# A change to a kernel

A Trainium2 kernel in raw Bass. Each change is traced through the code before it is run; then its result is given, and at the end why.

## The inputs

The reference program's inputs, by name, type and shape:

~~~text
x: float32 [4, 512, 512]
cond_2048: float32 [4, 512]
pos_BxS: int32 [4, 512]
mask_1x1xSxS_ff0: float32 [1, 1, 512, 512]
L0_cond_Wqkv: float32 [1536, 512]
L0_cond_q_bias: float32 [512]
L0_cond_v_bias: float32 [512]
L0_cond_scale_mul_log: float32 [1, 16, 1, 1]
L0_cond_Wproj: float32 [512, 512]
L0_cond_bproj: float32 [512]
L0_cond_Wada: float32 [3072, 512]
L0_cond_bada: float32 [3072]
L0_cond_Wfc1: float32 [2048, 512]
L0_cond_bfc1: float32 [2048]
L0_cond_Wfc2: float32 [512, 2048]
L0_cond_bfc2: float32 [512]
L1_cond_W_ada: float32 [1024, 512]
L1_cond_b_ada: float32 [1024]
L1_cond_Wq: float32 [512, 512]
L1_cond_Wkd: float32 [128, 512]
L1_cond_Wku: float32 [128, 128]
L1_cond_Wvu: float32 [128, 128]
L1_cond_Wo: float32 [512, 512]
L2_cond_ln1_w: float32 [512]
L2_cond_ln1_tw: float32 [512, 512]
L2_cond_ln2_w: float32 [512]
L2_cond_ln2_tw: float32 [512, 512]
L2_cond_Wq: float32 [512, 512]
L2_cond_Wk: float32 [64, 512]
L2_cond_Wv: float32 [64, 512]
L2_cond_Wo: float32 [512, 512]
L2_cond_Wg: float32 [2048, 512]
L2_cond_Wu: float32 [2048, 512]
L2_cond_Wd: float32 [512, 2048]
L3_cond_W1: float32 [8, 64, 256]
L3_cond_b1: float32 [8, 256]
L3_cond_W2: float32 [8, 256, 64]
L3_cond_b2: float32 [8, 64]
L3_cond_emb_W: float32 [512, 1024]
L3_cond_emb_b: float32 [1024]
L3_cond_ln_g: float32 [512]
L3_cond_ln_b: float32 [512]
L3_cond_out_W: float32 [512, 512]
L3_cond_out_b: float32 [512]
~~~

## The kernel

This version passes the check below. Parts that the changes do not touch are left out, as marked.

~~~python
from contextlib import ExitStack
import numpy as np
import concourse.bass as bass
from concourse import mybir
F32 = mybir.dt.float32
F32R = mybir.dt.float32r
I32 = mybir.dt.int32
ALU = mybir.AluOpType
ACT = mybir.ActivationFunctionType
AX = mybir.AxisListType
P = 128
B, T, C = 4, 512, 512
NT = T // P
NK = C // P
# ... lines 15 to 26 left out
class Scope:
    def __init__(self, nc, ctx, tag):
        self.nc, self.ctx, self.tag, self.sems = nc, ctx, tag, []
    def sb(self, name, shape, dt=F32):
        return self.ctx.enter_context(self.nc.sbuf_tensor(f"{self.tag}_{name}", shape, dt))
    def room(self, R, name, shape, offset, dt=F32):
        return self.at(name, shape, dt, R.W0 + offset)
    def at(self, name, shape, dt, offset):
        return self.nc.alloc_sbuf_tensor_at(f"{self.tag}_{name}", shape, dt, offset=offset)
    def ps(self, name, shape, dt=F32):
        return self.ctx.enter_context(self.nc.psum_tensor(f"{self.tag}_{name}", shape, dt))
    def sem(self, name):
        self.sems.append(self.ctx.enter_context(self.nc.semaphore(f"{self.tag}_{name}")))
# ... lines 40 to 73 left out
        mm = pe.matmul(ps[k * COLS:(k + 1) * COLS, 0:C], src[:, k, :], w[:, k, :], start=True, stop=True)
# ... lines 75 to 77 left out
        mm = pe.matmul(ps[:, m * B:(m + 1) * B], rows[:, m * P:(m + 1) * P], pick[:], start=True, stop=True)
# ... lines 79 to 87 left out
def inverse_deviations(v, R, i, first, last, eps, rms):
    part = slice(first, last)
    tiles = (R.rs4[:, 1, part], R.rs4[:, 0, part], R.rs4[:, 2, part], R.rs4[:, 3, part].bitcast(I32))
    if i == 0:
        v.drain()
        for n in range(first, last):
# ... lines 94 to 113 left out
GW = NK * 3 * P
QKV_AT = 4 * GW
def condition(nc, R, D, weights):
    with ExitStack() as ctx:
        S = Scope(nc, ctx, "cond")
# ... lines 119 to 123 left out
        stage = S.sb("stage", [P, NW, GW])
# ... lines 125 to 131 left out
        half = L2.D // 2
        pos = S.sb("pos", [P, B * NT], I32)
        posf = S.sb("posf", [P, B * NT])
        invf = S.sb("invf", [P, half])
        ang, trn = (S.sb(n, [P, B * NT, half]) for n in ("ang", "trn"))
        red, cosr = (S.room(R, n, [P, B * NT, half], a * KB) for n, a in (("red", 18), ("cosr", 20)))
        cosF = S.room(R, "cosF", [P, B * NT, 2 * half], 64 * KB)
        sinS = S.room(R, "sinS", [P, B * NT, 2 * half], 68 * KB)
# ... lines 140 to 142 left out
        ps = [S.ps(f"ps{i}", [P, 512]) for i in range(2)]
# ... lines 144 to 152 left out
        with nc.Block() as block:
            @block.sync
            def _(sp):
# ... lines 156 to 159 left out
                def chunk(i):
                    sp.dma_start(stage[:, i], D["l0a_w"][:, i * GW:(i + 1) * GW]).then_inc(chunk_in[i], 16)
# ... lines 162 to 192 left out
            def _(act):
# ... lines 194 to 198 left out
                def split_hi(i):
                    act.wait_ge(chunk_in[i], 16)
                    act.activation(wh[:, i * GW:(i + 1) * GW], stage[:, i, :], ACT.Copy).then_inc(chunk_hi, 1)
# ... lines 202 to 221 left out
                act.activation(sinS[:, :, half:], red[:], ACT.Sin).then_inc(tab_act, 1)
                act.wait_ge(tab_dve, 2)
                act.activation(cosF[:, :, 0:half], cosr[:], ACT.Sin).then_inc(tab_act, 1)
# ... lines 225 to 258 left out
            def _(v):
# ... lines 260 to 290 left out
                for i in range(NW):
                    v.wait_ge(chunk_hi, i + 1)
                    v.tensor_tensor(wl[:, i * GW:(i + 1) * GW], stage[:, i, :], f32(wh[:, i * GW:(i + 1) * GW]),
# ... lines 294 to 300 left out
                v.tensor_copy(cosF[:, :, half:], cosF[:, :, 0:half])
                v.tensor_scalar_mul(sinS[:, :, 0:half], sinS[:, :, half:], -1.0).then_inc(tab_done, 1)
# ... lines 303 to 308 left out
        self.tag, self.D, self.NG, self.nk, self.eps, self.rms = tag, D, NG, nk, eps, rms
# ... lines 310 to 337 left out
def attention(nc, R, D, L, scale_g, shift_g, nxt, fetched=()):
    U, NG, QW, KW, SW, NO = L.U, L.NG, L.QW, L.KW, L.SW, L.NO
# ... lines 340 to 342 left out
    NTILE = 4 * U
    LAG = 6
    AHEAD = 2 if L is L0 else 1
    NP = 8
    CL = 1
    PROJ0 = 0
    NORM0 = 7 if L is L0 else LAG + 1
    NORM_T = (0, 1, 3, 4) if L is L0 else (0, 1, 2, 3)
    VCP = max(LAG + 2, PROJ0 + NT + 3)
    GS = 4 * NT
    is0, is1, is2 = L is L0, L is L1, L is L2
    NS = 2 if is2 else 3
    VS = 2
    VALL = P if is1 else HD
    NSH = 2 if is0 else 1
    with ExitStack() as ctx:
        S = Scope(nc, ctx, L.tag)
# ... lines 360 to 362 left out
        elif is1:
# ... lines 364 to 379 left out
        raw = S.room(R, "raw", [P, NT, NR, QKW], 16 * KB) if is2 else S.sb("raw", [P, NT, NR, QKW])
# ... lines 381 to 388 left out
        V = S.sb("V", [P, VS, NT, L.VW])
        prob = S.sb("prob", [P, NP, T])
        tail_at = wl_at + 4 * WCOLS
        PT = S.sb("PT", [P, 4, T]) if is2 else S.room(R, "PT", [P, 4, T], tail_at)
        oTh = S.room(R, "oTh", [P, NK, T], tail_at + 8 * KB, F32R) if is1 else S.sb("oTh", [P, NK, T], F32R)
        oTl = S.sb("oTl", [P, NK, T], F32R)
        late = [S.at(f"late{i}", [P, NK * T], F32, nc.sbuf_base - (16 - 8 * i) * KB) for i in range(2)]
# ... lines 396 to 400 left out
        if is2:
            stage, = fetched
        elif is1:
# ... lines 404 to 425 left out
        if is1:
# ... lines 427 to 431 left out
            VF = S.sb("VF", [P, VS, 3, L.VW])
# ... lines 433 to 444 left out
        psA = [S.ps(f"psA{i}", [P, 512]) for i in range(2)]
# ... lines 446 to 455 left out
            S.sem(n) for n in ("pT_mm", "pT_done", "pv_done", "oh_done", "ol_done"))
        out_mm, out_done, g_in, xg_done = (S.sem(n) for n in ("out_mm", "out_done", "g_in", "xg_done"))
        ck_mm, ckh_done, ckl_done, v_mm, v_done = (
            S.sem(n) for n in ("ck_mm", "ckh_done", "ckl_done", "v_mm", "v_done"))
        chunks = split_chunks(WCOLS)
# ... lines 461 to 473 stand in the diff
        FETCHED = 2 if is2 else 0
        PIECES = [(3 * GW + o, GW // 2, 0, o) for o in (0, GW // 2)] + [(QKV_AT + o, C, 1, o) for o in range(0, NK * C, C)]
        PIECE_AT, NPIECES = 4, len(PIECES) if is0 else len(chunks)
# ... lines 477 to 483 stand in the diff
            return n - (NG - 2) * GS - NORM0
        def s_bank(n):
            n = n % NTILE
            return NS - 2 if n == NTILE - 1 and NTILE % NS else n % NS
        def since(n):
            return next(d for d in range(1, NTILE) if s_bank(n - d) == s_bank(n))
        def w3(w, off, n, k):
            return w[:, off + k * n:off + (k + 1) * n]
        def jobs(n, first, more):
# ... lines 493 to 504 stand in the diff
                    if 0 <= s - PROJ0 - NT < 2:
                        todo.append(("kv", NG, s - PROJ0 - NT))
                    if is1 and s - PROJ0 - NT == 2:
                        todo.append(("far", NG, 0))
            if is1 and first and n in MOD_AT:
                todo.append(("mod", 0, MOD_AT.index(n)))
            if is1 and first and n - 2 in MOD_AT:
                todo.append(("sum", 0, MOD_AT.index(n - 2)))
            if norm_step(n, more) in NORM_T:
# ... lines 514 to 521 stand in the diff
                if s >= GS - 4:
                    todo.append(("q", hg + 1, s - (GS - 4)))
                    if is0:
                        todo.append(("k", hg + 1, s - (GS - 4)))
# ... lines 526 to 541 stand in the diff
            for n, todo in enumerate(banked(first, more, not more)):
                m = n - LAG
                yield n, todo, before, None if (first and m < 0) or m > NTILE + CL else m
                before = todo
        with nc.Block() as block:
            @block.sync
            def _(sp):
# ... lines 549 to 551 left out
                elif is1:
# ... lines 553 to 560 left out
                if is0:
                    sp.dma_start(late[0][:, 0:GW], D["l0a_w"][:, 3 * GW:4 * GW]).then_inc(w_in[0], 16)
# ... lines 563 to 567 left out
                else:
                    for i, (o, n) in list(enumerate(chunks))[FETCHED:]:
# ... lines 570 to 572 left out
                if is1:
                    for n, g in enumerate(GROUPS):
# ... lines 575 to 577 left out
                if is0:
                    for b in range(B):
                        if b > 0:
                            sp.wait_ge(out_done, NT * b)
                        sp.dma_start(G[:], bcast_rows(D["gam_rows"][0, b])).then_inc(g_in, 16)
                        sp.dma_start(bG[:], bcast_rows(D["gam_rows"][1, b])).then_inc(g_in, 16)
                    sp.wait_ge(v_mm, 2 * NG * B)
# ... lines 585 to 590 left out
                else:
                    if is2:
# ... lines 593 to 595 left out
            def _(pe):
                freed = {0: [], 1: []}
# ... lines 598 to 602 left out
                def latent(bn, ps):
                    pe.wait_ge(hT_done, NT * (bn + 1))
                    for k in range(NK):
                        for i, (l, r) in enumerate(passes(wh, wl, hTh, hTl)):
                            mm = pe.matmul(ps[:], w3(l, o_kd, P, k), r[:, k, :], start=(k == 0 and i == 0),
                                           stop=(k == NK - 1 and i == 2))
                    mm.then_inc(ck_mm, 1)
                def product(ps, c0, n, t, cols):
                    for k in range(NK):
                        for i, (l, r) in enumerate(passes(hTh, hTl, wh, wl)):
                            mm = pe.matmul(ps[:, c0:c0 + n], l[:, k, t * P:(t + 1) * P], cols(r, k),
                                           start=(k == 0 and i == 0), stop=(k == NK - 1 and i == 2))
                    return mm
                def project(b, hg, t, ps):
# ... lines 617 to 621 left out
                    if is0:
                        mm = product(ps, 0, 256, t, lambda w, k: w3(w, hg % NG * GW, 384, k)[:, 0:256])
                    else:
                        mm = product(ps, 0, C, t, lambda w, k: w3(w, 0, WQ, k)[:, 0:C])
                    mm.then_inc(proj_done, 1)
                def project_kv(bn, i, ps):
                    for n, t in enumerate((2 * i, 2 * i + 1)):
                        if is1:
                            pe.wait_ge(ckl_done, bn + 1)
                            for m, (l, r) in enumerate(passes(ckh, ckl, wh, wl)):
                                mm = pe.matmul(ps[:, n * 256:(n + 1) * 256], l[:, t * P:(t + 1) * P],
                                               r[:, o_kv:o_kv + 256], start=(m == 0), stop=(m == 2))
                        else:
                            mm = product(ps, n * P, P, t, lambda w, k: w3(w, 0, WQ, k)[:, C:C + P])
                    mm.then_inc(proj_done, 1)
                def project_far(bn, ps):
                    pe.wait_ge(ckl_done, bn + 1)
                    for q in range(3):
                        for m, (l, r) in enumerate(passes(farh, farl, wh, wl)):
# ... lines 641 to 667 stand in the diff
                        freed[i] = [(hf_done, NT * bn - PRE + (x + 1))]
                    elif kind == "mod":
                        pe.wait_ge(wmod_in[x % 2], 16 * (x // 2 + 1))
                        if x == 0:
                            pe.wait_ge(c32_done, 1)
                        modulation_products(pe, c32, GROUPS[x], wmod[:, x % 2], psA[i]).then_inc(mod_mm, 1)
                        freed[i] = [(mod_rows, x + 1)]
                    elif kind == "sum":
                        pe.wait_ge(mod_rows, x + 1)
                        modulation_sums(pe, pick, rows, psA[i]).then_inc(mod_sum, 1)
                        freed[i] = [(mod_done, x + 1)]
                    elif kind == "ck":
                        latent(bn, psA[i])
                        freed[i] = [(ckl_done, bn + 1)]
                    elif kind == "proj":
                        project(b, hg, x, psA[i])
# ... lines 684 to 690 stand in the diff
                    elif kind == "far":
                        project_far(bn, psA[i])
                        freed[i] = [(raw_done, NRAW * (bn + 1))]
                    elif kind == "k":
                        if is0:
                            head_transposes(stack[:, :, x % SL, 1, :], psA[i], kT_mm)
                        else:
                            pe.wait_ge(kst_done, g + 1)
                            head_transposes(kst[:, :, x, :], psA[i], kT_mm)
                        freed[i] = [(kT_done, L.nks * g + (x + 1))]
                    elif kind == "q":
                        pe.wait_ge(st_done, 4 * g + (x + 1))
                        head_transposes(stack[:, :, x % SL, 0, :], psA[i], qT_mm)
# ... lines 704 to 710 stand in the diff
                    g = b * NG + hg
                    if qt == 0:
                        pe.wait_ge(qT_done, 4 * g + (j + 1))
                        if is0:
                            pe.wait_ge(kT_done, 4 * g + (j + 1))
                        elif j == 0:
                            pe.wait_ge(kT_done, L.nks * (g + 1))
                    if n >= since(n) or not first:
                        pe.wait_ge(min_done, b * NTILE + (n - since(n) + 1))
# ... lines 720 to 723 left out
                    elif is1:
# ... lines 725 to 730 left out
                def pT_copied(b, m):
                    return pT_done, NTILE * b + (m + 1)
                def transposes(b, m, first):
                    if not (first and m < 2):
                        pe.wait_ge(*pT_copied(b, m - 2))
                    pe.wait_ge(p_done, b * NTILE + (m + 1))
# ... lines 737 to 741 left out
                def weigh(b, u, first):
                    hg, qt = divmod(u % U, NT)
                    pe.wait_ge(*pT_copied(b, 4 * u + 3))
                    if qt == 0:
                        pe.wait_ge(v_done, (b * NG + (u // NT + 1)) * (2 if is0 else 1))
                    if qt == 0 and not (first and u == 0):
                        pe.wait_ge(oh_done, b * NG * NO + u // NT * NO)
                        pe.wait_ge(ol_done, b * NG * NO + u // NT * NO)
                    nk = L.parts[qt]
                    for c in range(nk):
                        for j in range(4):
                            o, row = divmod(j * HD, P)
                            v0 = j * HD if L.nk == 4 else 0
                            if is1 and c == 1:
                                v, rows = VF[0:FAR, hg % VS, qt - 1, :], FAR
                            else:
                                v, rows = V[:, hg % VS, qt if is1 else c, v0:v0 + HD], P
                            mm = pe.matmul(psO[o][row:row + HD, qt * P:(qt + 1) * P],
                                           v, PT[0:rows, j, c * P:(c + 1) * P],
                                           start=(c == 0), stop=(c == nk - 1))
                    mm.then_inc(pv_done, 1)
                def batch(b, first, more):
# ... lines 764 to 785 stand in the diff
                with pe.Fori(1, B - 1) as b:
                    batch(b, False, True)
                batch(B - 1, False, False)
            @block.scalar
            def _(act):
# ... lines 791 to 797 left out
                def raw_copy(b, hg, t, ps, start):
# ... lines 799 to 808 left out
                    else:
                        act.activation(raw[:, t, :, 0:QW], ps[:].rearrange("p (g w) -> p g w", w=QW), ACT.Copy,
                                       scale=0.125 if is2 else 1.0).then_inc(raw_done, 1)
                def kv_copy(b, hg, i, ps, start):
                    g = b * NG + hg
                    act.wait_ge(proj_done, NRAW * (b + (1 if hg == NG else 0)) + (NT + i + 1))
                    if not start and i == 0:
                        act.wait_ge(v_done, g)
# ... lines 817 to 840 left out
                def v_copy(b, hg):
# ... lines 842 to 844 left out
                    if is1:
                        act.activation(VF[0:FAR, hg % VS], farv[0:FAR, :, c0:c0 + HD], ACT.Copy)
                    act.activation(V[:, hg % VS], rawv[:, :, c0:c0 + HD], ACT.Copy).then_inc(v_done, 1)
                def run(job, i, b, bn, start=False):
                    kind, hg, x = job
                    g = b * NG + hg
                    if kind == "norm":
                        norm_evacuate(bn, x, psA[i])
                    elif kind == "mod":
                        act.wait_ge(mod_mm, x + 1)
                        if x > 0:
                            act.wait_ge(mod_sum, x)
                        act.activation(rows[:], psA[i][:], ACT.Copy).then_inc(mod_rows, 1)
                    elif kind == "ck":
                        act.wait_ge(ck_mm, bn + 1)
                        far_copy(farh, psA[i])
# ... lines 861 to 869 stand in the diff
                        kv_copy(b, hg, x, psA[i], start)
                    elif kind == "far":
                        act.wait_ge(proj_done, NRAW * (b + (1 if hg == NG else 0)) + NRAW)
                        act.activation(farv[0:FAR], psA[i][0:FAR, 0:3 * P].rearrange("p (q c) -> p q c", c=P),
                                       ACT.Copy).then_inc(raw_done, 1)
                    elif kind == "k":
                        slot = x if is0 else hg % 2 * L.nks + x
                        act.wait_ge(kT_mm, L.nks * g + (x + 1))
                        if is1:
                            k_copy(slot, psA[i]).then_inc(kT_done, 1)
                        else:
                            act.activation(kT[:, slot, :], psA[i][0:SW, :], ACT.Copy).then_inc(kT_done, 1)
                    elif kind == "q":
                        act.wait_ge(qT_mm, 4 * g + (x + 1))
                        act.activation(qT[:, x, :], psA[i][0:SW, :], ACT.Copy).then_inc(qT_done, 1)
                def exps(b, n):
                    w = L.width[n // 4 % NT]
                    act.wait_ge(min_done, b * NTILE + (n + 1))
# ... lines 888 to 891 left out
                def pT_copy(b, m, first):
                    u, j = divmod(m, 4)
# ... lines 894 to 896 left out
                    act.wait_ge(pT_mm, b * NTILE + (m + 1))
# ... lines 898 to 906 left out
                def batch(b, first, more):
                    for n, _, todo, m in steps(first, more):
                        copy = m is not None and m - CL < NTILE and not (first and m < CL)
                        if copy and (m - CL) % 4 > 0:
                            pT_copy(b, m - CL, first)
                        if n < NTILE:
                            exps(b, n)
                        if copy and (m - CL) % 4 == 0:
                            pT_copy(b, m - CL, first)
                        if is0 and first and 0 <= n - PIECE_AT < NPIECES:
                            o, w, i, at = PIECES[n - PIECE_AT]
# ... lines 918 to 920 left out
                            act.activation(wh[:, o:o + w], late[i][:, at:at + w], ACT.Copy).then_inc(w_hi, 1)
                        if is0 and first and n == GS + LAG + 1:
                            act.wait_ge(w_lo, NPIECES)
                        if n % GS == LAG + 1 and n <= NTILE + LAG + 1 and not (first and n == LAG + 1):
                            o_copy(b, n // GS - 1)
                        for job, i in todo:
                            run(job, i, b, b + 1)
                        if not is0 and n % GS == VCP and (n // GS < NG - 1 or more and n // GS == NG - 1):
                            v_copy(b, n // GS + 1)
                def split_hi(some):
                    for i in some:
                        o, n = chunks[i]
                        if i >= FETCHED:
                            act.wait_ge(w_in[i % 2], 16 * ((i - FETCHED) // 2 + 1))
# ... lines 935 to 946 stand in the diff
                with act.Fori(1, B - 1) as b:
                    batch(b, False, True)
                batch(B - 1, False, False)
                if NM:
                    act.wait_ge(pre_in, 16)
                    if is2:
# ... lines 953 to 956 left out
            @block.vector
            def _(v):
                def rows_of(b):
                    return 0 if beyond(b) else b * NT
                def tile_stats(n):
# ... lines 962 to 967 stand in the diff
                def norm_factors(b):
                    rms, gain, bias = ((nxt.rms, nxt.scale_g, nxt.shift_g) if beyond(b) else
                                       (L.rms, scale_g, shift_g))
                    at = 0 if beyond(b) else b
                    v.tensor_copy(rows_by[:, 0, :], R.rs4[:, 1, bass.ds(at * NT, NT)])
                    if not rms:
                        v.tensor_copy(rows_by[:, 1, :], R.mv[:, bass.ds(at * NT, NT), 0])
                    v.tensor_copy(mod[:, 0, :], R.M[:, gain, :, bass.ds(at, 1)].rearrange("p k o -> p (k o)"))
                    if not rms:
                        v.tensor_copy(mod[:, 1, :], R.M[:, bias, :, bass.ds(at, 1)].rearrange("p k o -> p (k o)"))
# ... lines 978 to 987 left out
                def norm_split(b, t, start=False):
                    tok = slice(t * P, (t + 1) * P)
                    hf = xn[:, t % XS, :].rearrange("p (k q) -> p k q", q=P)
                    if is0 and t == 0 and not start:
                        v.wait_ge(v_mm, 2 * NG * b)
# ... lines 993 to 1088 left out
                def run(job, i, b, bn, bo):
                    kind, hg, x = job
                    g = b * NG + hg
                    if kind == "sum":
                        v.wait_ge(mod_sum, x + 1)
                        modulation_bias(v, R, GROUPS[x], psA[i]).then_inc(mod_done, 1)
                        if GROUPS[x] == L3_SHIFT:
                            gain, bias = (R.gb[:, n, :, None].to_broadcast([P, NK, B]) for n in range(2))
                            v.drain()
                            v.tensor_tensor(shift[:], R.M[:, L3_SCALE], bias, ALU.mult)
                            v.drain()
                            v.tensor_tensor(R.M[:, L3_SHIFT], R.M[:, L3_SHIFT], shift[:], ALU.add)
                            v.tensor_tensor(R.M[:, L3_SCALE], R.M[:, L3_SCALE], gain, ALU.mult)
                    elif kind == "ck":
                        v.wait_ge(ckh_done, bn + 1)
                        far3 = psA[i][:, HALFB:HALFB + 3 * P].rearrange("p (q c) -> p q c", c=P)[:, :, 0:HALFB]
                        glob = psA[i][:, None, 0:NG_KEYS * HALFB:HALFB].to_broadcast([P, 3, NG_KEYS])
# ... lines 1106 to 1113 stand in the diff
                    v.wait_ge(s_done, b * NTILE + (n + 1))
                    if not (first and n < NP):
                        v.wait_ge(pT_mm, b * NTILE + (n - NP + 1))
                    other = mask[:, qt, 0:w] if L.masked else R.zero[:, 0:1].to_broadcast([P, w])
                    v.memset(beat[:, n % NP:n % NP + 1], 0.0)
# ... lines 1119 to 1121 left out
                def inverse_sums(b, u):
                    v.wait_ge(exp_done, b * NTILE + (4 * u + 4))
# ... lines 1124 to 1132 left out
                def residual(bo, t, ps):
                    v.wait_ge(out_mm, NT * bo + (t + 1))
                    x = R.X[:, bo * NT + t, :]
                    if is0:
                        if t == 0:
                            v.wait_ge(xg_done, bo + 1)
                        v.tensor_tensor(xn[:, t % XS, :], ps[:], G[:], ALU.mult)
                        v.drain()
                        v.tensor_tensor(x, x, xn[:, t % XS, :], ALU.add).then_inc(out_done, 1)
                    else:
                        v.tensor_tensor(x, ps[:], x, ALU.add).then_inc(out_done, 1)
                def prepare(b, s, hg):
# ... lines 1145 to 1161 left out
                    elif is2 and hg < NG:
# ... lines 1163 to 1170 left out
                    elif is2:
# ... lines 1172 to 1192 left out
                    if s in (STACK_AT):
                        stack_head(b, hg, STACK_AT.index(s))
                def batch(b, first, more):
                    for n, _, todo, m in steps(first, more):
                        hg, s = divmod(n, GS)
                        if n < NTILE:
                            minima(b, n, first)
                        if n % 4 == 0 and n <= NTILE and not (first and n == 0):
                            inverse_sums(b, n // 4 - 1)
                        if hg < NG and (more or hg < NG - 1):
                            prepare(b, s, hg + 1)
                        if is0 and first and 0 <= n - PIECE_AT - 1 < NPIECES:
                            o, w, i, at = PIECES[n - PIECE_AT - 1]
                            v.wait_ge(w_hi, n - PIECE_AT)
                            v.tensor_tensor(wl[:, o:o + w], late[i][:, at:at + w], f32(wh[:, o:o + w]),
# ... lines 1208 to 1212 left out
                        if not more:
                            statistics(n - LAST_AT, 0, LAST_TILE, nxt.eps, nxt.rms)
                        bn, x = b + 1 if more else B, norm_step(n, more)
                        if x == -2:
                            norm_factors(bn)
                        if x - 2 in NORM_T:
                            norm_split(bn, NORM_T.index(x - 2))
                        if x + 1 in NORM_T:
                            norm_rows(bn, NORM_T.index(x + 1))
                        if s == LAG + 2 and n <= NTILE + LAG + 2 and not (first and n == LAG + 2):
                            o_rest(b, hg - 1)
                        if NM and n == NTILE + LAG + 2:
# ... lines 1225 to 1228 left out
                        for job, i in todo:
                            run(job, i, b, b + 1, b - 1 if n <= NTILE else b)
# ... lines 1231 to 1248 left out
                if is2:
                    split_lo(range(len(chunks)))
                    v.wait_ge(small_in, 16 * NSMALL)
                elif is1:
                    split_lo([0])
                    for n in range(NT):
                        if n == 2 and EARLY > 1:
                            split_lo([1])
                        norm_split(0, n, True)
# ... lines 1258 to 1264 stand in the diff
                    qk_bias(0, 0)
                    qk_squares(0)
                    qk_norms()
                    rsqrt_guess(v, *qk_tiles)
                    rsqrt_newton(v, *qk_tiles)
# ... lines 1270 to 1272 left out
                else:
# ... lines 1274 to 1278 left out
                    for i in range(L.nks):
                        run(("k", 0, i), banks[("k", 0, i)], 0, 0, 0)
                for j in range(4):
                    stack_head(0, 0, j, True)
                    if is0:
                        run(("k", 0, j), banks[("k", 0, j)], 0, 0, 0)
# ... lines 1285 to 1341 left out
def mlp(nc, R, D, tag, swiglu, eps, scale_g, shift_g, weights):
# ... lines 1343 to 1346 left out
    with ExitStack() as ctx:
        S = Scope(nc, ctx, tag)
# ... lines 1349 to 1383 left out
        with nc.Block() as block:
# ... lines 1385 to 1406 left out
            def _(pe):
# ... lines 1408 to 1415 left out
                def down(s0, s):
                    par, g = divmod(s, B)
                    pe.wait_ge(hl_done, s0 * MT + MT * (s + 1))
                    for t in range(NT):
                        if s > 0:
                            pe.wait_ge(y_read, s0 * NT + (NT * (s - 1) + t + 1))
                        for m in range(MT):
                            for n, (l, r) in enumerate(passes(hidh, hidl, wh, wl)):
# ... lines 1424 to 1427 left out
                def body(i, first=False):
                    s0 = i * BODY
                    for s in range(BODY):
                        par, g = divmod(s, B)
# ... lines 1432 to 1445 left out
                def up(s0, s, with_norm=False):
                    par, g = divmod(s, B)
                    for m in range(MT):
                        if s > 0:
                            pe.wait_ge(hid_done if swiglu else act_done, s0 * MT + (MT * (s - 1) + m + 1))
                        for i, ps in ((0, psG), (1, psU)) if swiglu else ((0, psG),):
                            for k in range(NK):
                                for n, (l, r) in enumerate(passes(wh, wl, *turned(g))):
# ... lines 1454 to 1481 left out
            def _(act):
# ... lines 1483 to 1498 left out
                def body(i, more, first=False):
# ... lines 1500 to 1503 left out
                    for s in range(BODY):
                        par, g = divmod(s, B)
# ... lines 1506 to 1524 left out
                        if 1 <= g <= NM and (more or par == 0):
# ... lines 1526 to 1543 left out
            def _(v):
# ... lines 1545 to 1578 left out
                def residual(i, s, first=False):
                    g = s % B
                    for t in range(NT):
                        v.wait_ge(y_mm, i * (BODY * NT) + (NT * s + t + 1))
                        if swiglu:
                            x = R.X[:, g * NT + t, :]
                            v.tensor_tensor(x, psY[t][:], x, ALU.add).then_inc(y_read, 1)
                        else:
                            if s > 0:
                                v.wait_ge(x_done, i * (BODY * NT) + (NT * (s - 1) + t + 1))
                            v.tensor_tensor(share[:, t, :], psY[t][:], G[:, g, :], ALU.mult).then_inc(y_read, 1)
                def body(i, more, first=False):
                    for s in range(BODY):
                        par, g = divmod(s, B)
# ... lines 1593 to 1608 left out
                        if 1 <= g <= NM and (more or par == 0):
                            split_lo(1 - par, g - 1, i * (2 * NM) + NM * par + g)
                        if s > 0:
                            residual(i, s - 1, first)
                    residual(i, BODY - 1)
# ... lines 1614 to 1662 left out
def experts(nc, R, D):
# ... lines 1664 to 1670 left out
    with ExitStack() as ctx:
        S = Scope(nc, ctx, "l3")
# ... lines 1673 to 1701 left out
        yT_mm, z_done, zT_done, out_mm, xo_done, out_done, stored = (
            S.sem(n) for n in ("yT_mm", "z_done", "zT_done", "out_mm", "xo_done", "out_done", "stored"))
        chunks = split_chunks(WCOLS)
        def shared(first, last):
            seq = [] if first else [("z", k) for k in range(NK)]
            for e in range(HALF, E):
                seq += [] if first else [("o", e - HALF)]
                seq += [] if last else [("x", i) for i in X_AT.get(e, ())]
            return {job: i % 2 for i, job in enumerate(seq)}
        TAIL = {job: i % 2 for i, job in enumerate([("z", k) for k in range(NK)] + [("o", t) for t in range(NT)])}
        xT = (xT0, xT1)
        with nc.Block() as block:
            @block.sync
            def _(sp):
# ... lines 1716 to 1718 left out
                for i, (o, n) in enumerate(chunks):
# ... lines 1720 to 1722 left out
                for b in range(B):
                    for t in range(NT):
                        sp.wait_ge(out_done, NT * b + t + 1)
# ... lines 1726 to 1728 left out
            def _(pe):
                ring = []
                def bank(i, freed_by):
                    if len(ring) == 2:
                        pe.wait_ge(*ring.pop(0))
                    ring.append(freed_by)
                    return psX[i]
                def x_transposes(b, e, i):
                    ps = bank(i, (xT_done, b * E + (e + 1)))
# ... lines 1738 to 1751 left out
                def down(b, e, first):
# ... lines 1753 to 1756 left out
                    for m in range(MT):
                        w0 = o_w2 + (e * MT + m) * P
                        for n, (l, r) in enumerate(passes(wh, wl, hidh, hidl)):
# ... lines 1760 to 1769 left out
                def finish(b, banks):
                    pe.wait_ge(yn_done, NT * (b + 1))
                    for k in range(NK):
                        ps = bank(banks["z", k], (z_done, NK * b + (k + 1)))
# ... lines 1774 to 1776 left out
                def out_projection(b, t, i):
                    ps = bank(i, (out_done, NT * b + (t + 1)))
                    for k in range(NK):
                        if t == 0:
                            pe.wait_ge(zT_done, NK * b + (k + 1))
                        for i, (l, r) in enumerate(passes(zTh, zTl, wh, wl)):
                            mm = pe.matmul(ps[:], l[:, k, t * P:(t + 1) * P],
                                           r[:, o_wo + k * C:o_wo + (k + 1) * C], start=(k == 0 and i == 0),
                                           stop=(k == NK - 1 and i == 2))
                    mm.then_inc(out_mm, 1)
                def batch(b, first, last, par):
                    banks = shared(first, last)
                    ring[:] = [(xT_done, b * E + (E - 1)), (xT_done, b * E + E)]
                    for e in range(E):
                        if e + 1 < E:
                            up(b, e + 1, par)
                        elif not last:
                            up(b + 1, 0, 1 - par)
                        down(b, e, first)
                        if e + 1 == HALF and not first:
                            finish(b - 1, banks)
                        if e >= HALF:
                            if not first:
                                out_projection(b - 1, e - HALF, banks["o", e - HALF])
                            if not last:
                                if e == min(X_AT):
                                    pe.wait_ge(xs_done, NT * (b + 2))
                                for i in X_AT.get(e, ()):
                                    x_transposes(b + 1, i, banks["x", i])
                    y_transposes(b)
                    return banks
# ... lines 1808 to 1817 left out
                ring[:] = [(out_done, NT * (B - 1) - 1), (out_done, NT * (B - 1))]
                finish(B - 1, TAIL)
                for t in range(NT):
                    out_projection(B - 1, t, TAIL["o", t])
            @block.scalar
            def _(act):
                for i, (o, n) in enumerate(chunks):
# ... lines 1825 to 1837 left out
                def finish(b, banks):
                    for k in range(NK):
# ... lines 1840 to 1842 left out
                        act.activation(z[:, k % 2, :], psX[banks["z", k]][:], ACT.Silu,
# ... lines 1844 to 1848 left out
                def batch(b, first, last, par):
                    banks = shared(first, last)
                    for e in range(E):
                        if e + 1 < E:
                            hidden(b, e + 1, first)
                        elif not last:
                            hidden(b + 1, 0)
                        if e + 1 == HALF and not first:
                            finish(b - 1, banks)
# ... lines 1858 to 1862 left out
                        if not last:
                            for i in X_AT.get(e, ()):
# ... lines 1865 to 1878 left out
            def _(v):
# ... lines 1880 to 1920 left out
                def residual(b, t, i):
                    if t == 0:
                        v.wait_ge(xo_done, b + 1)
                    v.wait_ge(out_mm, NT * b + (t + 1))
                    x = R.X[:, bass.ds(b * NT + t, 1), :].rearrange("p o c -> p (o c)")
                    v.tensor_tensor(x, psX[i][:], x, ALU.add).then_inc(out_done, 1)
                def batch(b, first, last):
                    banks = shared(first, last)
# ... lines 1929 to 2095 left out
~~~

## The check

Each version is built for the chip and then run in the instruction-level simulator with its race detector on. The run must end, and the outputs must be finite and agree with the reference within bounds. A version can fail by a data race, a semaphore race, a deadlock, NaN or inf, wrong values, a read of memory that it has not written, or a refusal by the build. The simulator fills memory that was never written with NaN and refuses most reads of bytes that still belong to an earlier tile. The race detector takes semaphore waits and drains, with what follows from them, as order. Queue order serves between TensorE's matmuls and transposes, except in the row-tile case below; on another engine it does not order a compute instruction's write after an earlier compute instruction's read, whatever the distance. It also counts as data races, when nothing orders them, two engines on one PSUM bank and 32-partition quadrant, reads included; two matmuls from different row tiles of one tiling mode into one bank and quadrant; and two Pool instructions in which different Q7 cores both read or both write the same 16 partitions, the cores being counted from each operand's start partition. A wait on an engine's compute instruction covers its earlier compute instructions. Most reads of SBUF or PSUM bytes last written under another tensor's name are refused, padding included.

## Change 1, to the kernel above

~~~diff
--- before.py
+++ after.py
@@ -461,13 +461,14 @@
         WQ = C if is1 else 640
         EARLY = -(-o_wo // WCH)
         STACK_AT = (10, 11, 13, 14) if is0 else (10, 12, 13, 14)
-        usual = {2: 0, 4: 1, 6: 2, 9: 3}
-        PROJ_AT = {(0, s): 2 * NT + t for s, t in usual.items()}
-        PROJ_AT.update({(NG - 1, s): 2 * NT + t for s, t in usual.items()})
-        PROJ_AT.update({(NG - 2, 10): 2 * NT, (NG - 2, 11): 2 * NT + 1, (NG - 1, 0): NT + 2, (NG - 1, 1): NT + 3})
-        V_AT = (7, 8)
+        PROJ_AT = {n: (hg, t) for hg, at in ((2, (0, 2, 4, 11)), (3, (23, 24, 26, 27)), (4, (42, 43, 48, 49)),
+                                             (5, (50, 51, 52, 57))) for t, n in enumerate(at)}
+        V_AT = {n: (hg, t) for hg, at in ((1, (5, 6, 7, 8)), (2, (32, 33, 34, 35)), (3, (37, 38, 39, 40)),
+                                          (4, (53, 54, 55, 56))) for t, n in enumerate(at)}
         MOD_AT = (20, 22, 36, 38)
-        OUT_AT = (9, 10, 11, 20) if is0 else (12, 13, 14, 15)
+        OUT_AT = (((9, 10), (17, 18), (19, 20), (21, 22)) if not is2 else
+                  ((12, 12), (13, 13), (14, 14), (15, 15)))
+        LAST_OUT = OUT_AT[-1][1]
         NRAW = NT if is0 else NT + 3 if is1 else NT + 2
         NSMALL = 1 if is0 else 4 if is1 else 2
         PRE = 0 if is1 else NT
@@ -477,7 +478,7 @@
         FIRST_TILE = (B - 1) * NT if is2 else NT
         FIRST_AT = NT * NT + 1 if is2 else 2
         LAST_TILE = (B - 1) * NT
-        LAST_AT = 12 if is0 else 10 if is1 else 9
+        LAST_AT = 9 if is2 else 14
         def norm_step(n, more):
             if is2 and not more:
                 return n - GS - 11
@@ -493,12 +494,10 @@
             hg, s = divmod(n, GS)
             todo = []
             if hg < NG:
-                if is0:
-                    g, x = divmod(PROJ_AT.get((hg if hg >= NG - 2 else 0, s), -1), NT)
-                    if g >= 0 and (more or hg + g < NG):
-                        todo.append(("proj", hg + g, x))
-                if is0 and (more or hg + 1 < NG) and s in V_AT:
-                    todo.append(("v", hg + 1, V_AT.index(s)))
+                if is0 and n in PROJ_AT and (more or PROJ_AT[n][0] < NG):
+                    todo.append(("proj", *PROJ_AT[n]))
+                if is0 and n in V_AT and (more or V_AT[n][0] < NG):
+                    todo.append(("v", *V_AT[n]))
                 if not is0 and more and hg == NG - 1:
                     if 0 <= s - PROJ0 < NT:
                         todo.append(("proj", NG, s - PROJ0))
@@ -514,8 +513,9 @@
                 todo.append(("norm", 0, NORM_T.index(norm_step(n, more))))
             if more and is1 and hg == NG - 2 and s == NORM0 + NT + 2:
                 todo.append(("ck", 0, 0))
-            if not first and n in OUT_AT or n - NTILE in OUT_AT:
-                todo.append(("out", 0, OUT_AT.index(n % NTILE)))
+            for x, at in enumerate(half for tile in OUT_AT for half in tile):
+                if not first and n == at or n - NTILE == at:
+                    todo.append(("out", 0, x))
             if hg < NG and (more or hg < NG - 1):
                 if not is0 and s == GS - 5:
                     todo += [("k", hg + 1, i) for i in range(L.nks)]
@@ -526,16 +526,28 @@
             return todo
         START = (([] if PRE else [("norm", 0, t) for t in range(NT)]) + [("proj", 0, t) for t in range(NT)]
                  + ([("ck", 0, 0)] if is1 else [])
-                 + ([("v", 0, 0), ("v", 0, 1)] + [("proj", 1, t) for t in range(NT)] if is0 else
+                 + ([("v", 0, t) for t in range(NT)] + [("proj", 1, t) for t in range(NT)] if is0 else
                     [("kv", 0, 0), ("kv", 0, 1)] + ([("far", 0, 0)] if is1 else []))
                  + ([] if is0 else [("k", 0, i) for i in range(L.nks)]))
         for j in range(4):
             START += [("q", 0, j), ("k", 0, j)] if is0 else [("q", 0, j)]
+        def second(job):
+            return job[0] in ("v", "out") and job[2] % 2 == 1
+        def with_banks(todo, last=1, held=None):
+            out = []
+            for job in todo:
+                if second(job):
+                    last, held = held, None
+                else:
+                    last = 1 - (last if held is None else held)
+                    held = last if job[0] in ("v", "out") else held
+                out.append((job, last))
+            return out, last, held
         def banked(first, more, last):
-            n_, out = 0, []
-            for n in range(NTILE + (OUT_AT[-1] + 2 if last else 0)):
-                out.append([(job, (n_ + i) % 2) for i, job in enumerate(jobs(n, first, more))])
-                n_ += len(out[-1])
+            bank, held, out = 1, None, []
+            for n in range(NTILE + (LAST_OUT + 2 if last else 0)):
+                todo, bank, held = with_banks(jobs(n, first, more), bank, held)
+                out.append(todo)
             return out
         def steps(first, more):
             before = [] if first else [((kind, hg - NG, x), i) for (kind, hg, x), i in banked(first, True, False)[-1]]
@@ -641,27 +653,29 @@
                             mm = pe.matmul(ps[0:FAR, q * P:(q + 1) * P], l[:, q, :],
                                            r[:, o_kv + P:o_kv + 2 * P], start=(m == 0), stop=(m == 2))
                     mm.then_inc(proj_done, 1)
-                def project_v(hg, i, ps):
-                    for n, t in enumerate((2 * i, 2 * i + 1)):
-                        mm = product(ps, n * P, P, t, lambda w, k: w3(w, hg % NG * GW, 384, k)[:, 256:])
-                    mm.then_inc(v_mm, 1)
+                def project_v(hg, t, ps):
+                    mm = product(ps, t % 2 * P, P, t, lambda w, k: w3(w, hg % NG * GW, 384, k)[:, 256:])
+                    if t % 2 == 1:
+                        mm.then_inc(v_mm, 1)
                 def head_transposes(src, ps, done):
                     for t in range(NT):
                         mm = pe.transpose(ps[0:SW, t * P:(t + 1) * P].bitcast(F32R), src[:, t, :], R.identr[:])
                     mm.then_inc(done, 1)
-                def out_projection(bo, t, ps):
+                def out_projection(bo, x, ps):
+                    t, half = divmod(x, 2)
                     pe.wait_ge(ol_done, NG * NO * (bo + 1))
-                    if t == 0:
+                    if x == 0:
                         pe.wait_ge(w_lo, NPIECES)
-                    for k in range(NK):
+                    for k in range(2 * half, 2 * half + 2):
                         for i, (l, r) in enumerate(passes(oTh, oTl, wh, wl)):
                             mm = pe.matmul(ps[:], l[:, k, t * P:(t + 1) * P], w3(r, o_wo, C, k),
                                            start=(k == 0 and i == 0), stop=(k == NK - 1 and i == 2))
-                    mm.then_inc(out_mm, 1)
+                    if half:
+                        mm.then_inc(out_mm, 1)
                 def run(job, i, b, bn, bo):
                     kind, hg, x = job
                     g = b * NG + hg
-                    for w in freed[i]:
+                    for w in () if second(job) else freed[i]:
                         pe.wait_ge(*w)
                     if kind == "norm":
                         norm_transposes(bn, x, psA[i])
@@ -684,7 +698,7 @@
                         freed[i] = [(raw_done, NRAW * (g if is0 else bn) + (x + 1))]
                     elif kind == "v":
                         project_v(hg, x, psA[i])
-                        freed[i] = [(v_done, 2 * g + (x + 1))]
+                        freed[i] = [(v_done, 2 * g + (x // 2 + 1))]
                     elif kind == "kv":
                         project_kv(bn, x, psA[i])
                         freed[i] = [(raw_done, NRAW * bn + (NT + x + 1))]
@@ -704,7 +718,7 @@
                         freed[i] = [(qT_done, 4 * g + (x + 1))]
                     else:
                         out_projection(bo, x, psA[i])
-                        freed[i] = [(out_done, NT * bo + (x + 1))]
+                        freed[i] = [(out_done, NT * bo + (x // 2 + 1))]
                 def scores(b, n, first):
                     u, j = divmod(n, 4)
                     hg, qt = divmod(u, NT)
@@ -764,22 +778,22 @@
                     q_k = [(qT_done, 4 * NG * b + 4), (kT_done, L.nks * (NG * b + 1))]
                     freed[0], freed[1] = q_k, q_k
                     for n, todo, _, m in steps(first, more):
+                        if m is not None and m % 4 == CL and not (first and m == CL):
+                            weigh(b, m // 4 - 1, first)
                         if n + AHEAD < NTILE:
                             scores(b, n + AHEAD, first)
                         elif more and n < NTILE:
                             scores(b + 1, n + AHEAD - NTILE, False)
                         if m is not None and m < NTILE:
                             transposes(b, m, first)
-                        if m is not None and m % 4 == CL and not (first and m == CL):
-                            weigh(b, m // 4 - 1, first)
                         for job, i in todo:
                             run(job, i, b, b + 1, b - 1 if n < NTILE else b)
-                for n, job in enumerate(START):
+                for n, (job, i) in enumerate(with_banks(START)[0]):
                     if n == NT - PRE and not is0:
                         pe.wait_ge(w_lo, 1 if is1 else EARLY)
                     if is1 and n == 2 * NT:
                         pe.wait_ge(w_lo, EARLY)
-                    run(job, n % 2, 0, 0, 0)
+                    run(job, i, 0, 0, 0)
                 for n in range(AHEAD):
                     scores(0, n, True)
                 batch(0, True, True)
@@ -861,9 +875,9 @@
                         act.activation(ckh[:], psA[i][:], ACT.Copy).then_inc(ckh_done, 1)
                     elif kind == "proj":
                         raw_copy(b, hg, x, psA[i], start)
-                    elif kind == "v":
-                        act.wait_ge(v_mm, 2 * g + (x + 1))
-                        act.activation(V[:, hg % VS, 2 * x:2 * x + 2, :],
+                    elif kind == "v" and second(job):
+                        act.wait_ge(v_mm, 2 * g + (x // 2 + 1))
+                        act.activation(V[:, hg % VS, x - 1:x + 1, :],
                                        psA[i][:, 0:2 * P].rearrange("p (t c) -> p t c", t=2),
                                        ACT.Copy).then_inc(v_done, 1)
                     elif kind == "kv":
@@ -935,12 +949,12 @@
                         act.activation(wh[:, o:o + n], stage[:, i % 2, 0:n], ACT.Copy).then_inc(w_hi, 1)
                 if not is0:
                     split_hi(range(EARLY) if is2 else [0])
-                for n, job in enumerate(START):
+                for n, (job, i) in enumerate(with_banks(START)[0]):
                     if n == 2 and EARLY > 1 and is1:
                         split_hi([1])
                     if n == NT and not is0:
                         split_hi(range(min(EARLY, 2), len(chunks)))
-                    run(job, n % 2, 0, 0, True)
+                    run(job, i, 0, 0, True)
                 if not is0:
                     v_copy(0, 0)
                 batch(0, True, True)
@@ -962,6 +976,7 @@
                     v.bn_stats(R.st6[:, n, :], R.X[:, n, :])
                 def statistics(i, first, last, eps, rms):
                     if 0 <= i < last - first:
+                        v.drain()
                         tile_stats(first + i)
                     else:
                         inverse_deviations(v, R, i - (last - first), first, last, eps, rms)
@@ -1106,8 +1121,8 @@
                         v.tensor_tensor(farl[:, :, 0:NG_KEYS], glob, f32(farh[:, :, 0:NG_KEYS]), ALU.subtract)
                         v.tensor_tensor(farl[:, :, NG_KEYS:FAR], far3, f32(farh[:, :, NG_KEYS:FAR]), ALU.subtract)
                         v.tensor_tensor(ckl[:], psA[i][:], f32(ckh[:]), ALU.subtract).then_inc(ckl_done, 1)
-                    elif kind == "out":
-                        residual(bo, x, psA[i])
+                    elif kind == "out" and second(job):
+                        residual(bo, x // 2, psA[i])
                 def minima(b, n, first):
                     qt = n // 4 % NT
                     w = L.width[qt]
@@ -1258,7 +1273,7 @@
                         if n + 2 < NT:
                             norm_rows(0, n + 2)
                     split_lo(range(min(EARLY, 2), len(chunks)))
-                banks = {job: n % 2 for n, job in enumerate(START)}
+                banks = dict(with_banks(START)[0])
                 if is1:
                     run(("ck", 0, 0), banks[("ck", 0, 0)], 0, 0, 0)
                 if is0:
~~~

### Trace

1. Hunks in order.
 - Tables: `PROJ_AT` and `V_AT` become absolute steps, `OUT_AT` becomes pairs of steps, and `LAST_AT` becomes 14 for L0 and L1 (9 for L2).
 - `jobs`: a v job is one tile (x 0..3), and an out job is one half of a tile (x 0..7).
 - `START`, `second`, `with_banks`, `banked`: `psA` banks come from a rule that holds a bank across a pair; the tail is `LAST_OUT + 2` steps.
 - PE: `project_v` and `out_projection` are halved, `v_mm` and `out_mm` rise on the second half, a second half skips `freed`, and `weigh` moves ahead of `scores`.
 - ACT and Vector act on second halves only; `v.drain()` goes before `tile_stats`; Vector's START banks come from `with_banks`.

2. Bank rule by hand, L0, a middle batch. Start is last=1, held=None. Proj at 0, 2, 4 take banks 0, 1, 0. v0 at 5 takes 1 and holds it, and v1 at 6 returns to 1. v2 and v3 (7, 8) take 0. Out x0 and x1 (9, 10) take 1. Proj at 11 takes 0. Can another job land in a held bank? At 39, v t2 takes bank A and the norm job takes 1-A; at 40, v t3 takes A and norm again takes 1-A. Every ordinary job while held gets `1 - held`, and no two pairs overlap, so a partial out sum stays alone in its bank.

3. Accumulation. Out half 0 has k=0,1 with `start` on the first matmul; half 1 has k=2,3 with `stop` at k=3. Nothing else clears that bank in between. For v, the second half's `start` clears written bits of the whole bank, but the Trainium skill's PSUM page says bits only, not data, so finished columns 0..127 survive. Both halves go to different columns and are read after `v_mm`.

4. Bank release. `freed[i]` for v is `2 * g + (x // 2 + 1)`, for out `NT * bo + (x // 2 + 1)`. With g=0, x=0..3 give 1,1,2,2, and ACT raises `v_done` at x=1 and x=3. It waits on `v_mm` 1 and 2, raised by the same x. Out x=6,7 give 4bo+4, and Vector's `residual(bo, x // 2)` waits on `out_mm` 4bo+4. The skipped wait on a second half is harmless: no reader is released before its increment.

5. Is `before` in batch 1 the same as what batch 0 really used? It is computed with first=False. For L0, non-first has four out pairs, each flipping once with nothing between, so an even count; first has none. For L1, `MOD_AT` gives four mod and four sum jobs against the four pairs, also even. L2 has four pairs within single steps. The last step's banks agree, and the last users of both banks are q/k jobs, which match `freed[0], freed[1] = q_k`.

6. V slots (VS=2). v of group 4 goes to slot 0, where group 2 lives. Group 2's last weigh is u=11, m=49, n=55. The first pair is at PE 53, 54, so ACT copies it at step 55, the same step. `v_mm` at PE 54 does not cover the weigh at 55. At ACT 55, `pT_copy` of m-CL=48 (j=0) and `o_copy(b, 2)` both come before `run`. The latter reads psO, which that weigh completes, and the former overwrites `PT[:, 0]`, which it reads. Their wait lines are left out; both need `pv_done`, and such a wait also orders the V write. Group 3 repeats this: t1 at 38, ACT 39, group 1's last weigh n=39. Group 1: t1 at 6, ACT 7, weigh(b, -1) at n=7. Group 2's v at 32..35 is well past 23.

7. V readiness. Weigh of group h starts at n=16h+11: groups 1, 2, 3 at 27, 43, 59, and next group 0 at 75. Copies end at ACT 9, 36, 41, 57. `v_done` is reached.

8. Can the moved `weigh` deadlock? It waits for `pT_copied` of 4u+3 = m-2, made at ACT step n-1 before `exps`. That copy needs the transpose of PE step n-2. Scores(n+1) have already been issued in L0, scores(n) where AHEAD=1. `oh_done`/`ol_done` for qt=0 at n=11 come from steps 7 and 8. ACT's pT_copy at step n waits for this weigh, already issued, so the order is not circular.

9. oTh/oTl reuse. Out x=7 runs at PE 22. Group 0's `o_copy` is at ACT 23 and follows weigh u=3 at PE 23 (m=17). PE issues out x=7 first, so the wait on that weigh covers the read. In the last batch outs run at 73..86, Vector handles 86 at 87, and the loop length 64+24=88 includes it.

10. hT reuse. Last v of group 3 is PE 40; `norm_split` t=0 is at Vector 41 and waits `v_mm` 2*NG*(b+1), reached at 40. Two norm jobs share a bank at 39 and 40: PE waits for `hf_done` of the first, from ACT 40, whose scores were issued at PE 38. No cycle. Proj of group 4 stays at 42, 43, 48, 49.

11. raw. Group 2's tiles move to PE 0, 2, 4, 11 and group 5's to 50, 51, 52, 57. The waits in `raw_copy` and the slots for L0 are left out. START already produces groups 0 and 1, which suits alternating slots: group 0's stacks precede n=0, and group 4's end at s=14, before the next 64. Projections end at 11, 27, 49, 57. Nothing printed conflicts.

12. Statistics, last batch. Residual tiles 8..11 fall at Vector 11, 19, 21, 23; with LAST_AT=14 their `bn_stats` fall at 22, 23, 24, 25. All come later, and the new `v.drain()` orders read after write. L2: residuals 13..16, stats 17..20. `inverse_deviations` starts at 26 and `norm_factors` needs it at 37; its stage count is partly left out, but there are eleven steps of room.

13. `with_banks(START)` for L0: proj 0,1,0,1, v 0,0,1,1, proj 0,1,0,1, then q/k. All three engines use it. L1 and L2 have no v or out there, so they get the old n % 2.

14. Weighing: no certain fault appears. The riskiest access is the ACT write of V at step 55 (and 39, 7) beside the same step's weigh. It is closed by `weigh` standing first on PE and by `pT_copy`/`o_copy` standing before `run` on ACT. Remaining doubt lies in unseen `raw_copy`, G and deviation-stage lines. The forecast is a pass.

Verdict before the run: it passes the check (chance of passing: 75 in 100).

### Result

The version passed the check. It also gave the right result on a Trainium2 chip.

## Why change 1 passed

A near version failed with a data race:

~~~text
RaceCondition: Single-core race (core 0)
READ(res_X) without proper synchronization with prior op WRITE(res_X) which is DVE instruction #1320, but this READ is only synchronized with DVE instructions through #1319.
Prior Instruction I-8645 : DVE TensorTensor out=[dt.float32@res_X_set+5632:[[8192, 128], [1, 512]]] in=[dt.float32@res_X_set+5632:[[8192, 128], [1, 512]], dt.float32@l0a_xn_set+512:[[1024, 128], [1, 512]]] op=AluOpType.add  update:S[l0a_out_done]++1
Current Instruction I-8659 : DVE BNStats out=[dt.float32@res_st6_set+66:[[96, 128], [1, 6]]] in=[dt.float32@res_X_set+5632:[[8192, 128], [1, 512]]] 
~~~

From that version to this one:

~~~diff
--- before.py
+++ after.py
@@ -977,4 +977,5 @@
                 def statistics(i, first, last, eps, rms):
                     if 0 <= i < last - first:
+                        v.drain()
                         tile_stats(first + i)
                     else:
~~~

The reported place is `R.X` tile 11 in L0's last batch. Out half x=7 is issued at PE step 22, so Vector runs `residual(2, 3)` at step 23. With `LAST_AT` 14, `statistics(n - LAST_AT, ...)` reads that tile at step 25. Both run on DVE, and `v.drain()` before `tile_stats(first + i)` orders them.

The near version lacks only that line. Its message names offset 5632 = 11 × 512, the residual's `add` (#1320), then `BNStats` into `st6` offset 66 = 11 × 6, ordered only through #1319. Tiles 8, 9 and 10 are written at 11, 19 and 21 and read at 22, 23 and 24. The drain inside a later `residual` (19, 21 or 23) already covers each. Tile 11 has no later residual before its read.

The rule is the check's: semaphore waits and drains give order. The message confirms that DVE queue order does not. The Trainium skill's Vector page also says the automatic pipeline DRAIN does not make a same-engine read after write safe.

The old kernel had the same two-step gap (21 to 23). Its protection is likely a drain or wait in left-out `prepare` lines. The near version's effect on a chip: not run.

The trace in hindsight. The forecast was right. Step 12 decided it: residuals at 11, 19, 21, 23, statistics at 22 to 25, and "the new `v.drain()` orders read after write". It did not single out tile 11 as the one without another drain, and step 14 named the V write riskiest instead.

Recounted: V weighs at n=55, 39 and 23, readiness at 27, 43, 59, 75, and the last batch's 88 steps.

Steps 6, 8 and 9 rest on left-out waits in `pT_copy` and `o_copy`, step 11 on `raw_copy`, and step 12 on the left-out stages of `inverse_deviations`. The pass settles these for the simulator, and the correct chip run shows no wrong result there.

To carry over. When residual writes and the statistics that read the same tiles are rescheduled on Vector, find for each tile an explicit drain, or a semaphore wait that covers the write, between write and read; in L0, drains in later residuals cover only the earlier tiles.
